# A change to a kernel

A Trainium2 kernel in Tile for eight cores. Each change is traced through the code before it is run; then its result is given, and at the end why.

## The inputs

From the reference program:

~~~python
kernel_name = 'mk_adj_resnorm_d4_adj_r2_50ebd6'
~~~

The reference program's inputs, by name, type and shape, before any split over the cores:

~~~text
x: bfloat16 [2048, 256]
adj: bfloat16 [2048, 2048]
L0_gnn_t: bfloat16 [1]
L0_gnn_weight: bfloat16 [256, 256]
L2_gnn_Wq: bfloat16 [256, 2048]
L2_gnn_Wk: bfloat16 [256, 2048]
L2_gnn_Wv: bfloat16 [256, 2048]
L2_gnn_Wout: bfloat16 [2048, 256]
L3_gnn_weight: bfloat16 [256, 256]
L3_gnn_bias: bfloat16 [256]
~~~

## The kernel

This version passes the check below. Parts that the changes do not touch are left out, as marked.

~~~python
import numpy as np
import ml_dtypes
import concourse.bass as bass
import concourse.tile as tile
from concourse import mybir
BF = mybir.dt.bfloat16
F32 = mybir.dt.float32
ALU = mybir.AluOpType
ACTF = mybir.ActivationFunctionType
GROUPS = [list(range(8))]
EPS = 1e-5
ORD = [(rh, 2 * c2 + cc_) for c2 in range(4) for rh in range(2) for cc_ in range(2)]
ESHIFT = 40.0
INV_LO, INV_HI = 1e-30, 2e-9
def input_shard_spec():
    return {"L2_gnn_Wout": (("core_a", "core_b", "hbm"), None)}
def kernel(tc, ins, outs):
    nc = tc.nc
    out = outs[0]
    ident_np = np.eye(128, dtype=np.float32).astype(ml_dtypes.bfloat16)
    sel_np = np.zeros((128, 2, 4, 128), np.float32)
    for p in range(128):
# ... lines 23 to 28 left out
    def dep(later, earlier):
        tc.add_manual_dep(later.ins, earlier.ins.name,
                          mybir.DependencyInfo(mybir.DependencyClass.Sync, mybir.DependencyReason.DATA),
                          reason="dma order")
    with tc.sbuf_pool(name="sb", bufs=1) as sb, tc.sbuf_pool(name="wk", bufs=3) as wk, \
            tc.psum_pool(name="ps", bufs=1) as ps:
        def T(shape, name, dt=BF, tag=None):
            return sb.tile(shape, dt, name=name, tag=tag or name)
        def bank(tag, dt=F32, bufs=1):
            return ps.tile([128, 512] if dt == F32 else [128, 1024], dt, name=f"bank_{tag}", tag=tag, bufs=bufs)
        pid = nc.sync.partition_id()
        ident = T([128, 128], "ident")
        adjR = [T([128, 2048], f"adjR{t}", tag="r3" + "ab"[t]) for t in range(2)]
        xs = T([128, 2, 8, 256], "xs", tag="r0")
        xo = T([128, 2, 256], "xo")
        W0 = T([128, 2, 256], "W0")
        W3 = T([128, 2, 256], "W3")
        tt = T([128, 1], "tt")
        Wq = T([128, 2, 2048], "Wq")
        Wk = T([128, 2, 2048], "Wk")
        Wv = T([128, 2, 2048], "Wv", tag="r4")
        Wo = T([128, 2, 256], "Wo")
        sel = T([128, 2, 4, 128], "sel")
        biasb = T([128, 256], "biasb")
        adj = ins["adj"]
        x = ins["x"]
        xv = x[:, :].rearrange("(p h c) d -> p h c d", h=2, c=8)
        nc.scalar.dma_start(out=ident[:], in_=ident_d[:, :])
        nc.scalar.dma_start(out=xs[:, 0, 0:4], in_=xv[:, 0, 0:4])
        nc.scalar.dma_start(out=xs[:, 0, 4:6], in_=xv[:, 0, 4:6])
        aown = adj[bass.ds(pid * 256, 256), :].rearrange("(p t) m -> t p m", t=2)
        xown = x[bass.ds(pid * 256, 256), :].rearrange("(p t) m -> p t m", t=2)
        for nt in range(2):
            nc.sync.dma_start(out=adjR[nt][:], in_=aown[nt])
        nc.sync.dma_start(out=xs[:, 0, 6:8], in_=xv[:, 0, 6:8])
        nc.sync.dma_start(out=xs[:, 1], in_=xv[:, 1])
        nc.sync.dma_start(out=tt[:], in_=ins["L0_gnn_t"][None, :].to_broadcast([128, 1]))
        nc.sync.dma_start(out=xo[:], in_=xown)
        nc.sync.dma_start(out=W0[:], in_=ins["L0_gnn_weight"][:, :].rearrange("(k p) e -> p k e", p=128))
        nc.sync.dma_start(out=Wo[:], in_=ins["L2_gnn_Wout"][:, :].rearrange("(k p) e -> p k e", p=128))
        nc.sync.dma_start(out=Wv[:], in_=ins["L2_gnn_Wv"][:, :].rearrange("(k p) e -> p k e", p=128))
        wkv = ins["L2_gnn_Wk"][:, :].rearrange("(k p) e -> p k e", p=128)
        nc.sync.dma_start(out=Wk[:, :, 0:512], in_=wkv[:, :, 0:512])
        wqv = ins["L2_gnn_Wq"][:, :].rearrange("(k p) (v t e) -> t p k v e", p=128, v=4, t=2)
        Wqv = Wq[:].rearrange("p k (v t e) -> p t k v e", v=4, t=2)
        def load_wq(t):
            return [nc.sync.dma_start(out=Wqv[:, t, k], in_=wqv[t][:, k]) for k in range(2)]
        load_wq(0)
        nc.sync.dma_start(out=W3[:], in_=ins["L3_gnn_weight"][:, :].rearrange("(k p) e -> p k e", p=128))
        late1 = [nc.sync.dma_start(out=Wk[:, :, 512:2048], in_=wkv[:, :, 512:2048])] + load_wq(1)
        x1s = T([128, 2, 258], "x1s")
        x1g = [T([128, 8, 258], f"x1g{t}", tag=f"rx{t}") for t in range(2)]
        ETo = T([128, 4, 16, 64], "ETo", tag="r5")
        ETg = [T([128, 8, 16, 64], f"ETg{q}") for q in range(4)]
        recvP = T([128, 8, 256], "recvP")
        recvA = T([128, 4, 256], "recvA")
        recvB = T([128, 4, 256], "recvB")
        x3s = T([128, 2, 256], "x3s")
        x3g = [T([128, w, 256], f"x3g{t}") for t, w in enumerate((8, 4, 4))]
        hs = T([128, 2, 256], "hs")
        cen = T([128, 2, 256], "cen")
        W3c = T([128, 2, 256], "W3c")
# ... lines 91 to 96 left out
        for _ in range(11):
            nc.tensor.matmul(pw[:], lhsT=wz[:, 0:128], rhs=wz[:], start=True, stop=True)
        mhalf = T([128, 2], "mhalf", F32)
        phalf = T([128, 2], "phalf", F32)
# ... lines 101 to 103 left out
        ones2 = T([128, 128], "ones2")
        nc.gpsimd.memset(mhalf[:], -0.5)
        nc.gpsimd.memset(phalf[:], 0.5)
        nc.gpsimd.memset(esh[:], ESHIFT)
        nc.gpsimd.memset(ones[:], 1.0)
        nc.gpsimd.memset(onesf[:], 1.0)
        nc.gpsimd.memset(ones2[:], 1.0)
        nc.gpsimd.memset(x1s[:, :, 256:257], 1.0)
        nc.gpsimd.memset(x1s[:, :, 257:258], 0.0)
        nc.gpsimd.memset(epsb[:], EPS)
        nc.gpsimd.memset(cen[:], -1.0 / 256.0)
        for k in range(2):
            blk = cen[:, k, k * 128:k * 128 + 128]
            nc.gpsimd.tensor_tensor(blk, blk, ident[:], ALU.add)
        ttf = T([128, 1], "ttf", F32)
        omt = T([128, 1], "omt", F32)
        def vec_copy(o, i):
            nc.vector.tensor_copy(o, i)
        def act_copy(o, i):
            nc.scalar.copy(o, i)
        def stats_a(v, lo=0, hi=128):
            st = wk.tile([128, 6], F32, name="ln_st")
            mv = wk.tile([128, 2], F32, name="ln_mv")
            rstd = wk.tile([128, 1], F32, name="ln_rstd")
            nc.vector.bn_stats(st[lo:hi], v)
            nc.vector.bn_aggr(mv[lo:hi], st[lo:hi])
            nc.vector.tensor_scalar(rstd[lo:hi], mv[lo:hi, 1:2], EPS, None, ALU.add)
            def fin():
                nc.gpsimd.tensor_tensor(rstd[lo:hi], rstd[lo:hi], mhalf[lo:hi, 0:1], ALU.pow)
                return mv[lo:hi, 0:1], rstd[lo:hi]
            return fin
        def stats_s(v, lo=0, hi=128, eps=None):
            st = wk.tile([128, 6], F32, name="ln_st")
            mv = wk.tile([128, 2], F32, name="ln_mv")
            rstd = wk.tile([128, 1], F32, name="ln_rstd")
            nc.vector.bn_stats(st[lo:hi], v)
            nc.vector.bn_aggr(mv[lo:hi], st[lo:hi])
            nc.scalar.activation(rstd[lo:hi], mv[lo:hi, 1:2], ACTF.Sqrt, bias=epsb[lo:hi] if eps is None else eps)
            def fin():
                nc.vector.reciprocal(rstd[lo:hi], rstd[lo:hi])
                return mv[lo:hi, 0:1], rstd[lo:hi]
            return fin
        def norm(o, v, m, r):
            return nc.vector.tensor_scalar(o, v, m, r, ALU.subtract, ALU.mult)
        shared = [g[:] for g in x1g] + [e[:] for e in ETg] + [recvP[:], recvA[:], recvB[:]] + [g[:] for g in x3g] + [g[:] for g in yg]
        with tc.collective(replica_groups=GROUPS, shared_outs=shared, sems=17) as cc:
            sem = list(cc.sems)
            def gather(dst, src, pat, **kw):
                s = sem.pop(0)
                r = cc.remote_dma_broadcast_einops(dst, src, remote_sem=s, repeat=pat, **kw)
                cc.wait_inc(s, 16, acquire=[dst])
                return cc.last_trigger
            def exchange(dst, src):
                s = sem.pop(0)
                cc.remote_dma_broadcast_einops(dst, src, remote_sem=s, rearrange="R (S i) j d -> S (R i) j d")
                cc.wait_inc(s, 16, acquire=[dst])
            def exchange_rows(dst, srcs):
                s = sem.pop(0)
                for q, src in enumerate(srcs):
                    cc.remote_dma_broadcast_einops(dst[64 * q:64 * q + 64], src, remote_sem=s, rearrange="R (S i) j d -> S (i j) R d")
                cc.wait_inc(s, 16 * len(srcs), acquire=[dst])
            ET = mybir.EngineType
            with tc.manual_schedule(engines={ET.PE, ET.DVE, ET.Activation, ET.Pool}):
                adjT = T([128, 16, 256], "adjT", tag="rA")
                adjTv = adjT[:].rearrange("p (a r b) n -> p r a b n", a=4, r=2)
                adjTi = adjT[:].rearrange("p (g e k t) n -> p t e g k n", g=2, e=2, k=2)
                cnt = T([128, 2], "cnt", F32)
                rcnt = T([128, 2], "rcnt", F32)
                inc = T([128, 2, 2048], "inc", tag="r2")
                sd = T([128, 2, 128], "sd", tag="x3T")
                sB = T([128, 256], "sB", tag="ys")
                xoT = T([128, 2, 256], "xoT", F32)
                zT = T([128, 2, 256], "zT")
                pz = [bank(f"O{i}") for i in range(4)]
                def adj_tr(nt, rh, ev):
                    pt = bank("A", BF, 3)
                    for c in range(8):
                        nc.tensor.transpose(pt[:, c * 128:c * 128 + 128], adjR[nt][:, 8 * rh + c::16], ident[:])
                    return lambda: ev(adjTv[:, rh, :, :, nt * 128:nt * 128 + 128], pt[:].rearrange("p (a b n) -> p a b n", a=4, b=2))
                def count(nt):
                    nc.vector.tensor_scalar(inc[:, nt, :], adjR[nt][:, :], 0.0, 0.0, ALU.is_gt, ALU.add,
                                            accum_out=cnt[:, nt:nt + 1])
                    nc.vector.tensor_scalar(rcnt[:, nt:nt + 1], cnt[:, nt:nt + 1], 1e-24, None, ALU.max)
                    nc.gpsimd.tensor_tensor(rcnt[:, nt:nt + 1], rcnt[:, nt:nt + 1], mhalf[:, 0:1], ALU.pow)
                def scale_b(pb):
                    for nt in range(2):
                        nc.vector.tensor_scalar(sd[:, nt, :], ident[:], rcnt[:, nt:nt + 1], None, ALU.mult)
                    nc.tensor.matmul(pb, lhsT=ones2[:], rhs=sd[:].rearrange("p t n -> p (t n)"), start=True, stop=True)
                    nc.vector.tensor_copy(sB[:], pb)
                def inc_mask(t):
                    nc.vector.tensor_scalar(incT[t][:].rearrange("p (g e k) n -> p (g e k) n", g=2, e=2),
                                            adjT[:, t::2, :], 0.0, None, ALU.is_gt)
                def inc_half(t, e):
                    return incT[t][:].rearrange("p (g e k) n -> p e g k n", g=2, e=2)[:, e]
                def inc_mul(eng, t, e):
                    for g in range(2):
                        o = inc_half(t, e)[:, g]
                        eng.tensor_tensor(o, o, sB[:, None, :].to_broadcast([128, 2, 256]), ALU.mult)
                def inc_add(eng, t, e):
                    o = inc_half(t, e)
                    for g in range(2):
                        eng.tensor_tensor(o[:, g], o[:, g], adjTi[:, t, e, g], ALU.add)
                def l0(nt, rh, c0=0, c1=8):
                    for c in range(c0, c1):
                        for dt in range(2):
                            nc.tensor.matmul(pz[2 * nt + dt][:, 0:128], lhsT=xs[:, rh, c, dt * 128:dt * 128 + 128],
                                             rhs=adjT[:, ORD.index((rh, c)), nt * 128:nt * 128 + 128],
                                             start=(rh == 0 and c == 0), stop=(rh == 1 and c == 7))
                def z_out(nt):
                    sl = slice(nt * 128, nt * 128 + 128)
                    for dt in range(2):
                        nc.vector.scalar_tensor_tensor(zT[:, dt, sl], pz[2 * nt + dt][:, 0:128], ttf[:], xoT[:, dt, sl], ALU.mult, ALU.add)
                def y_mm(nt):
                    py = bank("M") if nt == 0 else bank("O0")
                    nc.tensor.matmul(py[:, 0:256], lhsT=ident[:], rhs=xo[:, nt, :], start=True, stop=False)
                    for dt in range(2):
                        nc.tensor.matmul(py[:, 0:256], lhsT=zT[:, dt, nt * 128:nt * 128 + 128], rhs=W0[:, dt, :], start=False, stop=(dt == 1))
                    return py
                def exp_adj(q):
                    nc.scalar.activation(ETo[:, q], adjT[:, :, 64 * q:64 * q + 64], ACTF.Exp, scale=2.0, bias=esh[:])
                def mask_adj(q):
                    eq = wk.tile([128, 16, 64], BF, name="eq", bufs=1)
                    nc.vector.tensor_scalar(eq[:], adjT[:, :, 64 * q:64 * q + 64], 0.0, None, ALU.not_equal)
                    nc.vector.tensor_tensor(ETo[:, q], ETo[:, q], eq[:], ALU.mult)
                gat = []
                def send_e(q):
                    for lo, hi in ([(0, 4), (4, 16)] if q == 0 else [(0, 16)]):
                        gat.append(gather(ETg[q][:, :, lo:hi, :], ETo[:, q, lo:hi, :], "R p k i -> S p R k i"))
                WvT = None
                def wvt(c2, ev):
                    pt = bank("A", BF, 3) if c2 < 3 else bank("M", BF)
                    for cc_ in range(2):
                        c = 2 * c2 + cc_
                        for dpt in range(2):
                            for dt in range(2):
                                o = cc_ * 512 + dpt * 256 + dt * 128
                                nc.tensor.transpose(pt[:, o:o + 128],
                                                    Wv[:, dt, c * 256 + dpt * 128:c * 256 + dpt * 128 + 128], ident[:])
                    ev(WvT[:, 2 * c2:2 * c2 + 2], pt[:].rearrange("p (c a b) -> p c a b", c=2, a=2))
                def wvo_at(dt, c2):
                    if c2 < 2:
                        return Wvo[:, dt, c2]
                    return Wv[:, dt, 512 * c2:512 * c2 + 512].rearrange("p (c e) -> p c e", c=2)
                def wvo(c2, dt, pw, ev):
                    for cc_ in range(2):
                        c = 2 * c2 + cc_
                        for dpt in range(2):
                            nc.tensor.matmul(pw[:, cc_ * 256:cc_ * 256 + 256], lhsT=WvT[:, c, dpt, dt * 128:dt * 128 + 128],
                                             rhs=Wo[:, dpt, :], start=(dpt == 0), stop=(dpt == 1))
                    ev(wvo_at(dt, c2), pw[:].rearrange("p (c e) -> p c e", c=2))
                def send_x1(t):
                    for e in range(2):
                        gather(x1g[t][:, 4 * e:4 * e + 4, :], x1s[e::2, t, :], "R (i k) d -> S (R i) k d", sizes={"k": 4})
                e0 = adj_tr(0, 0, act_copy)
                e1 = adj_tr(0, 1, vec_copy)
                e0()
                count(0)
                e1()
                l0(0, 0, 0, 4)
                e2 = adj_tr(1, 0, act_copy)
                e2()
                e3 = adj_tr(1, 1, act_copy)
                e3()
                count(1)
                l0(0, 0, 4, 8)
                l0(1, 0)
                incT = [T([128, 8, 256], f"incT{h}", tag="r3" + "ab"[h]) for h in range(2)]
                inc_mask(0)
                pt = bank("M", BF)
                for dt in range(2):
                    for nt in range(2):
                        nc.tensor.transpose(pt[:, dt * 256 + nt * 128: dt * 256 + nt * 128 + 128],
                                            xo[:, nt, dt * 128:dt * 128 + 128], ident[:])
                pb = bank("A", F32, 3)
                scale_b(pb[:, 0:256])
                nc.vector.tensor_copy(ttf[:], tt[:])
                nc.vector.tensor_scalar(omt[:], ttf[:], -1.0, 1.0, ALU.mult, ALU.add)
                nc.scalar.activation(xoT[:], pt[:, 0:512].rearrange("p (a b) -> p a b", a=2), ACTF.Copy, scale=omt[:])
                inc_mul(nc.vector, 0, 0)
                inc_add(nc.gpsimd, 0, 0)
                l0(0, 1)
                z_out(0)
                exp_adj(0)
                exp_adj(1)
                l0(1, 1, 0, 5)
                y0 = y_mm(0)
                l0(1, 1, 5, 8)
                inc_mul(nc.vector, 0, 1)
                fin0 = stats_a(y0[:, 0:256])
                z_out(1)
                m0, r0 = fin0()
                ln0 = norm(x1s[:, 0, 0:256], y0[:, 0:256], m0, r0)
                send_x1(0)
                WvT = T([128, 8, 2, 256], "WvT", tag="r0")
                wvt(0, act_copy)
                y1 = y_mm(1)
                inc_add(nc.vector, 0, 1)
                fin1 = stats_a(y1[:, 0:256])
                wvt(1, act_copy)
                inc_mask(1)
                m1, r1 = fin1()
                ln1 = norm(x1s[:, 1, 0:256], y1[:, 0:256], m1, r1)
                send_x1(1)
                for d in late1:
                    dep(d, ln1)
                wvt(2, act_copy)
                wvt(3, act_copy)
                for e in range(2):
                    inc_mul(nc.vector, 1, e)
                    inc_add(nc.vector, 1, e)
                Wvo = T([128, 2, 2, 2, 256], "Wvo")
                for dt in range(2):
                    wvo(0, dt, bank(("O3", "O0")[dt]), act_copy)
                exp_adj(2)
                exp_adj(3)
                mask_adj(0)
                send_e(0)
                x2o = T([128, 2, 256], "x2o")
                x2T = T([128, 2, 256], "x2T")
                rdeg = T([128, 2], "rdeg", F32)
                p1 = [bank(f"O{1 + nt}") for nt in range(2)]
                for t in range(2):
                    for e in range(2):
                        for nt in range(2):
                            for k in range(4):
                                nc.tensor.matmul(p1[nt][:, 0:257], lhsT=inc_half(t, e)[:, k % 2, k // 2, nt * 128:nt * 128 + 128],
                                                 rhs=x1g[t][:, 4 * e + k, 0:257], start=(t + e + k == 0), stop=(t + e + k == 5))
                nb = 0
                for c2 in range(1, 3):
                    for dt in range(2):
                        wvo(c2, dt, bank(("O3", "M", "O0")[nb % 3]), act_copy)
                        nb += 1
                lns = []
                for nt in range(2):
                    v = wk.tile([128, 256], F32, name="v")
                    lns.append((v, p1[nt], *[wk.tile([128, w], F32, name=nm) for w, nm in ((6, "ln_st"), (2, "ln_mv"), (1, "ln_rstd"))]))
                def l1_ops(nt):
                    v, p, st, mv, rstd = lns[nt]
                    nc.vector.reciprocal(rdeg[:, nt:nt + 1], p[:, 256:257])
                    yield
                    nc.vector.scalar_tensor_tensor(v[:], p[:, 0:256], rdeg[:, nt:nt + 1], x1s[:, nt, 0:256], ALU.mult, ALU.add)
                    yield
                    nc.vector.bn_stats(st[:], v[:])
                    yield
                    nc.vector.bn_aggr(mv[:], st[:])
                    yield
                    nc.vector.tensor_scalar(rstd[:], mv[:, 1:2], EPS, None, ALU.add)
                    nc.gpsimd.tensor_tensor(rstd[:], rstd[:], mhalf[:, 0:1], ALU.pow)
                    yield
                    norm(x2o[:, nt, :], v[:], mv[:, 0:1], rstd[:])
# ... lines 354 to 358 left out
                def x2_tr(nt):
                    pt = bank("A", BF, 3)
                    for dt in range(2):
                        nc.tensor.transpose(pt[:, dt * 128:dt * 128 + 128], x2o[:, nt, dt * 128:dt * 128 + 128], ident[:])
                    vec_copy(x2T[:, :, nt * 128:nt * 128 + 128], pt[:, 0:256].rearrange("p (a b) -> p a b", a=2))
                x2_tr(0)
                w30 = []
                wvo(3, 0, bank("M"), lambda o, i: w30.append((o, i)))
                x2_tr(1)
                act_copy(*w30[0])
                wvo(3, 1, bank("O3"), act_copy)
                adjC = None
                def center_w_mm():
                    pw = bank("O0")
                    for dt in range(2):
                        for k in range(2):
                            nc.tensor.matmul(pw[:, dt * 256:dt * 256 + 256], lhsT=cen[:, k, dt * 128:dt * 128 + 128],
                                             rhs=W3[:, k, :], start=(k == 0), stop=(k == 1))
                    return lambda: act_copy(W3c[:], pw[:].rearrange("p (a b) -> p a b", a=2))
                KT = [T([128, 8, 256], f"KT{t}", tag="r3" + "ab"[t]) for t in range(2)]
                QT = T([128, 2, 2048], "QT", tag="r2")
                Vp = [T([128, 8, 257], f"Vp{rh}", tag=f"rx{rh}") for rh in range(2)]
                for rh in range(2):
                    nc.gpsimd.memset(Vp[rh][:, :, 256:257], 1.0)
                def proj_t(W, dst, c2, dpt, ev):
                    pk = bank("A", F32, 3)
                    for cc_ in range(2):
                        c = 2 * c2 + cc_
                        for dt in range(2):
                            nc.tensor.matmul(pk[:, cc_ * 256:cc_ * 256 + 256],
                                             lhsT=W[:, dt, c * 256 + dpt * 128:c * 256 + dpt * 128 + 128],
                                             rhs=x2T[:, dt, :], start=(dt == 0), stop=(dt == 1))
                    ev(dst[dpt][:, 2 * c2:2 * c2 + 2, :], pk[:].rearrange("p (c r) -> p c r", c=2))
                def proj_q(q, dpt, ev):
                    pk = bank("A", F32, 3)
                    for v in range(4):
                        c = 2 * v + q // 2
                        for dt in range(2):
                            nc.tensor.matmul(pk[:, v * 128:v * 128 + 128],
                                             lhsT=Wq[:, dt, c * 256 + dpt * 128:c * 256 + dpt * 128 + 128],
                                             rhs=x2T[:, dt, :].rearrange("p (t r h u) -> p h t r u", t=2, r=8, h=2)[:, q % 2],
                                             start=(dt == 0), stop=(dt == 1))
                    ev(QT[:, dpt, q * 512:q * 512 + 512].rearrange("p (x t v) -> p v t x", t=2, v=4),
                       pk[:].rearrange("p (v t x) -> p v t x", v=4, t=2))
                def proj_v(c2, rh, ev):
                    pk = bank("A", F32, 3)
                    for dt in range(2):
                        nc.tensor.matmul(pk[:], lhsT=x2T[:, dt, rh * 128:rh * 128 + 128], rhs=wvo_at(dt, c2), start=(dt == 0), stop=(dt == 1))
                    ev(Vp[rh][:, 2 * c2:2 * c2 + 2, 0:256], pk[:].rearrange("p (c e) -> p c e", c=2))
# ... lines 408 to 419 left out
                def rows(q):
                    return q // 2, 64 * (q % 2), 64 * (q % 2) + 64
                def add_heads(pm, q):
                    rv = recvB if q == 3 else recvA
                    nc.tensor.matmul(pm[:, 0:256], lhsT=ident[:], rhs=x2o[:, 1, :], start=True, stop=False)
                    for j in range(4):
                        nc.tensor.matmul(pm[:, 0:256], lhsT=sel[:, q % 2, j, :], rhs=rv[:, j, :], start=False, stop=(j == 3))
                def add_heads_t(q, pts, ev):
                    b = q - 2
                    rv = recvB if b else recvA
                    rc = slice(64 * b, 64 * b + 64)
                    for dt in range(2):
                        dc = slice(dt * 128, dt * 128 + 128)
                        nc.tensor.matmul(pts[dt], lhsT=x2o[:, 1, dc], rhs=ident[:, rc], start=True, stop=False)
                        for j in range(4):
                            nc.tensor.matmul(pts[dt], lhsT=rv[:, j, dc], rhs=sel[:, b, j, rc], start=False, stop=(j == 3))
                    for dt in range(2):
                        ev(vT[b][:, dt, :], pts[dt])
                def residual(lo, hi, nt, v, m, r):
                    rs = wk.tile([128, 1], F32, name="rs")
                    nc.vector.tensor_tensor(rs[lo:hi], r, sdeg[lo:hi, nt:nt + 1], ALU.mult)
                    norm(x3o[lo:hi, :], v, m, rs[lo:hi])
                    nc.gpsimd.tensor_tensor(xb[lo:hi, nt, :], x3o[lo:hi, :], bs[lo:hi, nt, :], ALU.add)
                def x3_tr(nt, tag, hi=128):
                    pt = bank(tag, BF, 3 if tag == "A" else 1)
                    for dt in range(2):
                        nc.tensor.transpose(pt[:, dt * hi:dt * hi + hi], x3s[0:hi, nt, dt * 128:dt * 128 + 128], ident[0:hi, 0:hi])
                    act_copy(x3T[:, :, 0:hi], pt[:, 0:2 * hi].rearrange("p (a b) -> p a b", a=2))
                def times_w(aT, W, tag, lo=0, hi=128):
                    ph = bank(tag, F32, 3 if tag == "A" else 1)
                    for dt in range(2):
                        nc.tensor.matmul(ph[lo:hi, 0:256], lhsT=aT[:, dt, :], rhs=W[:, dt, :], start=(dt == 0), stop=(dt == 1))
                    return ph
                def send_h(piece):
                    if piece == 0:
                        gather(x3g[0][:], hs[:, 0, :], "R p d -> S p R d")
                    else:
                        gather(x3g[piece][:], hs[64 * piece - 64:64 * piece, 1, :], "R (k i) d -> S (R i) k d", sizes={"k": 4})
# ... lines 458 to 478 left out
                def score(q, n, between=None):
                    rh, c = ORD[n]
                    S = bank("A", F32, 3)
# ... lines 482 to 484 left out
                    ex = wk.tile([128, 512], BF, name="ex")
                    P = wk.tile([128, 512], BF, name="P", bufs=8)
# ... lines 487 to 497 left out
                def range_check(qs):
                    w = 4 * len(qs)
                    r = rsum[:, qs[0]:qs[-1] + 1, :].rearrange("p q j -> p (q j)")
                    nc.vector.scalar_tensor_tensor(bad[:, 0:w], r, INV_LO, r, ALU.max, ALU.not_equal)
                    nc.vector.scalar_tensor_tensor(bad[:, w:2 * w], r, INV_HI, r, ALU.min, ALU.not_equal)
                def count_bad(w, pf):
                    nc.tensor.matmul(pf, lhsT=ones[:], rhs=bad[:, 0:w], start=True, stop=True)
                def unsafe(k):
                    return nc.values_load(flag[0:1, k:k + 1].bitcast(I32), min_val=0, max_val=0x7fffffff)
                Ob = {}
                def pv1(q, n, P, j):
                    rh, c = ORD[n]
                    nc.tensor.matmul(Ob[q][j][:, 0:257], lhsT=P[:, j::4], rhs=Vp[rh][:, c, :], start=(n == 0), stop=(n == 15))
                def pv(q, n, P):
                    if n == 0:
                        Ob[q] = [bank(f"O{j}") for j in range(4)]
                    for j in range(4):
                        pv1(q, n, P, j)
                    if n == 15:
                        for j in range(4):
                            nc.vector.reciprocal(rsum[:, q, j:j + 1], Ob[q][j][:, 256:257])
                        if q == 2:
                            range_check([0, 1, 2])
                        for j in range(4):
                            normalise(q, j)
                def normalise(q, j, dve=None):
                    o = partB[:, j, :] if q == 3 else partA[:, q, j, :]
                    rs = rsum[:, q, j:j + 1]
                    if j % 2 if dve is None else dve:
                        nc.vector.tensor_scalar(o, Ob[q][j][:, 0:256], rs, None, ALU.mult)
                    else:
                        nc.scalar.activation(o, Ob[q][j][:, 0:256], ACTF.Copy, scale=rs)
                def softmax_with_max(q, row, j, late):
                    for r in range(8):
                        nc.sync.dma_start(out=fbA[16 * r:16 * r + 16, 0, :], in_=adj[bass.ds(row + 2 * j + 256 * r, 16, step=8), :])
                    qx = wk.tile([128, 2, 128], BF, name="qx", bufs=1)
# ... lines 534 to 538 left out
                    for b in range(4):
                        S = bank(tag)
# ... lines 541 to 550 left out
                    mx = wk.tile([128, 1], F32, name="mx")
                    sm = wk.tile([128, 1], F32, name="sm")
# ... lines 553 to 563 left out
                    O = bank(tag)
# ... lines 565 to 568 left out
                def add_x3(jt):
                    nc.tensor.matmul(py[jt][:, 0:256], lhsT=ident[:], rhs=xb[:, jt, :], start=False, stop=(jt == 1))
                def agg(jt, piece, lo=0, hi=8):
                    s0, w = ((0, 8), (8, 4), (12, 4))[piece]
                    for k in range(lo, min(w, hi)):
                        nc.tensor.matmul(py[jt][:, 0:256], lhsT=adjC[:, s0 + k, jt::2], rhs=x3g[piece][:, k, :],
                                         start=(piece == 0 and k == 0), stop=(jt == 0 and piece == 2 and k == w - 1))
                w3c_out = center_w_mm()
                for dpt in range(2):
                    proj_t(Wk, KT, 0, dpt, act_copy if dpt else vec_copy)
                for dpt in range(2):
                    proj_q(0, dpt, act_copy if dpt else vec_copy)
                w3c_out()
                for rh in range(2):
                    proj_v(0, rh, act_copy if rh else vec_copy)
                bg = []
                def step():
                    while bg:
                        try:
                            next(bg[0])
                            return
                        except StopIteration:
                            bg.pop(0)
                pend = []
                def check_a():
                    pd = bank("M")
                    for jt in range(2):
                        nc.tensor.matmul(pd[:, jt:jt + 1], lhsT=csum[:, jt::2], rhs=onesf[:], start=True, stop=True)
                    count_bad(24, pd[0:1, 4:28])
                    nc.vector.tensor_reduce(flag[0:1, 0:1], pd[0:1, 4:28], mybir.AxisListType.X, ALU.max)
                    vec_copy(deg[:], pd[:, 0:2])
                    nc.gpsimd.tensor_tensor(dis[:], deg[:], mhalf[:], ALU.pow)
                    nc.gpsimd.tensor_tensor(sdeg[:], deg[:], phalf[:], ALU.pow)
                    nc.gpsimd.tensor_scalar(epsd[:], deg[:], EPS, None, ALU.mult)
                    for nt in range(2):
                        nc.gpsimd.tensor_scalar(bs[:, nt, :], biasb[:], sdeg[:, nt:nt + 1], None, ALU.mult)
                def branch_a():
                    nonlocal fbS, fbA, fbT, PT, hsum
                    fbS = T([128, 2048], "fbS", F32, tag="Wq")
                    fbA = T([128, 2, 2048], "fbA", tag="Wk")
                    fbT = T([128, 2048], "fbT", F32, tag="r0")
                    PT = T([128, 16, 128], "PT", tag="r5")
                    with tc.If(unsafe(0) != 0):
                        with tc.For_i(0, 2, 1) as fq:
                            with tc.For_i(0, 4, 1) as fj:
                                softmax_with_max(fq, fq * 128, fj, False)
                        with tc.For_i(0, 4, 1) as fj:
                            softmax_with_max(2, 1, fj, False)
                    exchange_rows(recvP[:], [partA[:, q] for q in range(2)])
                    exchange(recvA[:], partA[:, 2])
                    hsum = T([128, 4, 256], "hsum", F32, tag="ETg0")
                for q in range(4):
                    for n in range(16):
# ... lines 622 to 624 left out
                        if q == 0 and n in (2, 5, 9):
                            for dpt in range(2):
                                proj_t(Wk, KT, {2: 1, 5: 2, 9: 3}[n], dpt, act_copy if dpt else vec_copy)
                        if q == 0 and n in (3, 6, 10):
                            for rh in range(2):
                                proj_v({3: 1, 6: 2, 10: 3}[n], rh, act_copy if rh else vec_copy)
                        if q == 0 and n == 10:
                            adjC = T([128, 16, 256], "adjC", tag="rA")
                            late = []
                            acol = adj[:, bass.ds(pid * 256, 256)]
                            late.append(nc.sync.dma_start(out=adjC[:, 0:8, :], in_=acol.rearrange("(r p t) j -> t p r j", t=2, p=128)[0]))
                            ahi = acol.rearrange("(r s i t) j -> r t i s j", r=8, t=2, s=8)
                            for r in range(8):
                                late.append(nc.sync.dma_start(out=adjC[16 * r:16 * r + 16, 8:16, :], in_=ahi[r, 1]))
                            late.append(nc.sync.dma_start(out=sel[:], in_=sel_d[:, :].rearrange("p (b j m) -> p b j m", b=2, j=4)))
                            late.append(nc.sync.dma_start(out=biasb[:], in_=ins["L3_gnn_bias"][None, :].to_broadcast([128, 256])))
                            for d in late:
                                dep(d, gat[-1])
                        if q == 0 and n == 15:
                            partA = T([128, 3, 4, 256], "partA", tag="r4")
                        if q < 3 and n in (12, 14):
                            proj_q(q + 1, (n - 12) // 2, vec_copy)
                        if q == 1 and n == 4:
                            csum = T([128, 256], "csum", F32)
                            nc.gpsimd.tensor_tensor(csum[:], adjC[:, 0, :], adjC[:, 1, :], ALU.add)
                            for kt in range(2, 16):
                                nc.gpsimd.tensor_tensor(csum[:], csum[:], adjC[:, kt, :], ALU.add)
                        pend.append((q, n, score(q, n, {(3, 3): check_a, (3, 5): branch_a}.get((q, n)))))
                        if q == 3 and n >= 14:
                            if n == 14:
# ... lines 655 to 662 left out
                        if q == 3 and n == 7:
                            bg.append(tail01())
                        if n < 12:
                            step()
# ... lines 667 to 673 left out
                normalise(3, 2)
                normalise(3, 3, False)
                while bg:
                    step()
                pm2 = bank("M")
                add_heads(pm2, 2)
                range_check([3])
                py = [bank("A", F32, 3), bank("A", F32, 3)]
                pf = bank("A", F32, 3)
                count_bad(8, pf[0:1, 0:8])
                add_heads_t(2, [pm2[:, 256:320], pm2[:, 320:384]], act_copy)
                agg(0, 0, 0, 6)
                normalise(3, 1)
# ... lines 687 to 691 left out
                junk = T([128, 1], "junk", F32)
                nc.scalar.activation(junk[:], epsb[:], ACTF.Sqrt)
                v2 = pm2[0:64, 0:256]
                m2, r2 = stats_a(v2, 0, 64)()
                h2 = times_w(vT[0], W3c, "A", 0, 64)
                nc.vector.tensor_scalar(hs[0:64, 1, :], h2[0:64, 0:256], r2, dis[0:64, 1:2], ALU.mult, ALU.mult)
                agg(0, 0, 6, 8)
                pm3 = bank("O2")
                add_heads(pm3, 3)
                v3 = pm3[64:128, 0:256]
                add_heads_t(3, [bank("O3")[:, 0:64], bank("O1")[:, 0:64]], act_copy)
                h3 = times_w(vT[1], W3c, "O0", 64, 128)
                fin3 = stats_s(v3, 64, 128)
                send_h(1)
                m3, r3 = fin3()
                nc.vector.tensor_scalar(hs[64:128, 1, :], h3[64:128, 0:256], r3, dis[64:128, 1:2], ALU.mult, ALU.mult)
                send_h(2)
                residual(0, 64, 1, v2, m2, r2)
# ... lines 710 to 724 left out
~~~

## The check

Each version is built for the chip and then run in the instruction-level simulator with its race detector on. The run must end, and the outputs must be finite and agree with the reference within bounds. A version can fail by a data race, a semaphore race, a deadlock, NaN or inf, wrong values, a read of memory that it has not written, or a refusal by the build. The simulator fills memory that was never written with NaN and refuses most reads of bytes that still belong to an earlier tile. Tile gives a tile its slot at its first write; tiles of one tag take their slots in the order in which the code first writes them, while other ready work may be reordered; a deadlock over slots is found when the kernel is built.

## Change 1, to the kernel above

~~~diff
--- before.py
+++ after.py
@@ -65,17 +65,19 @@
         nc.sync.dma_start(out=tt[:], in_=ins["L0_gnn_t"][None, :].to_broadcast([128, 1]))
         nc.sync.dma_start(out=xo[:], in_=xown)
         nc.sync.dma_start(out=W0[:], in_=ins["L0_gnn_weight"][:, :].rearrange("(k p) e -> p k e", p=128))
+        wvv = ins["L2_gnn_Wv"][:, :].rearrange("(k p) e -> p k e", p=128)
+        nc.sync.dma_start(out=Wv[:, :, 0:1024], in_=wvv[:, :, 0:1024])
+        nc.sync.dma_start(out=Wv[:, :, 1024:2048], in_=wvv[:, :, 1024:2048])
         nc.sync.dma_start(out=Wo[:], in_=ins["L2_gnn_Wout"][:, :].rearrange("(k p) e -> p k e", p=128))
-        nc.sync.dma_start(out=Wv[:], in_=ins["L2_gnn_Wv"][:, :].rearrange("(k p) e -> p k e", p=128))
         wkv = ins["L2_gnn_Wk"][:, :].rearrange("(k p) e -> p k e", p=128)
         nc.sync.dma_start(out=Wk[:, :, 0:512], in_=wkv[:, :, 0:512])
         wqv = ins["L2_gnn_Wq"][:, :].rearrange("(k p) (v t e) -> t p k v e", p=128, v=4, t=2)
         Wqv = Wq[:].rearrange("p k (v t e) -> p t k v e", v=4, t=2)
         def load_wq(t):
             return [nc.sync.dma_start(out=Wqv[:, t, k], in_=wqv[t][:, k]) for k in range(2)]
-        load_wq(0)
-        nc.sync.dma_start(out=W3[:], in_=ins["L3_gnn_weight"][:, :].rearrange("(k p) e -> p k e", p=128))
-        late1 = [nc.sync.dma_start(out=Wk[:, :, 512:2048], in_=wkv[:, :, 512:2048])] + load_wq(1)
+        late1 = load_wq(0)
+        late1.append(nc.sync.dma_start(out=W3[:], in_=ins["L3_gnn_weight"][:, :].rearrange("(k p) e -> p k e", p=128)))
+        late1.append(nc.sync.dma_start(out=Wk[:, :, 512:2048], in_=wkv[:, :, 512:2048]))
         x1s = T([128, 2, 258], "x1s")
         x1g = [T([128, 8, 258], f"x1g{t}", tag=f"rx{t}") for t in range(2)]
         ETo = T([128, 4, 16, 64], "ETo", tag="r5")
@@ -172,22 +174,27 @@
                 inc = T([128, 2, 2048], "inc", tag="r2")
                 sd = T([128, 2, 128], "sd", tag="x3T")
                 sB = T([128, 256], "sB", tag="ys")
-                xoT = T([128, 2, 256], "xoT", F32)
+                xoT = T([128, 2, 256], "xoT")
+                W0s = T([128, 2, 2, 256], "W0s", tag="recvP")
                 zT = T([128, 2, 256], "zT")
                 pz = [bank(f"O{i}") for i in range(4)]
                 def adj_tr(nt, rh, ev):
                     pt = bank("A", BF, 3)
                     for c in range(8):
                         nc.tensor.transpose(pt[:, c * 128:c * 128 + 128], adjR[nt][:, 8 * rh + c::16], ident[:])
-                    return lambda: ev(adjTv[:, rh, :, :, nt * 128:nt * 128 + 128], pt[:].rearrange("p (a b n) -> p a b n", a=4, b=2))
+                    o, i = adjTv[:, rh, :, :, nt * 128:nt * 128 + 128], pt[:].rearrange("p (a b n) -> p a b n", a=4, b=2)
+                    if isinstance(ev, tuple):
+                        return [lambda h=h, f=f: f(o[:, 2 * h:2 * h + 2], i[:, 2 * h:2 * h + 2]) for h, f in enumerate(ev)]
+                    return lambda: ev(o, i)
                 def count(nt):
                     nc.vector.tensor_scalar(inc[:, nt, :], adjR[nt][:, :], 0.0, 0.0, ALU.is_gt, ALU.add,
                                             accum_out=cnt[:, nt:nt + 1])
                     nc.vector.tensor_scalar(rcnt[:, nt:nt + 1], cnt[:, nt:nt + 1], 1e-24, None, ALU.max)
                     nc.gpsimd.tensor_tensor(rcnt[:, nt:nt + 1], rcnt[:, nt:nt + 1], mhalf[:, 0:1], ALU.pow)
-                def scale_b(pb):
-                    for nt in range(2):
-                        nc.vector.tensor_scalar(sd[:, nt, :], ident[:], rcnt[:, nt:nt + 1], None, ALU.mult)
+                def scale_d(nt):
+                    nc.vector.tensor_scalar(sd[:, nt, :], ident[:], rcnt[:, nt:nt + 1], None, ALU.mult)
+                def scale_b():
+                    pb = bank("A", F32, 3)[:, 0:256]
                     nc.tensor.matmul(pb, lhsT=ones2[:], rhs=sd[:].rearrange("p t n -> p (t n)"), start=True, stop=True)
                     nc.vector.tensor_copy(sB[:], pb)
                 def inc_mask(t):
@@ -195,14 +202,12 @@
                                             adjT[:, t::2, :], 0.0, None, ALU.is_gt)
                 def inc_half(t, e):
                     return incT[t][:].rearrange("p (g e k) n -> p e g k n", g=2, e=2)[:, e]
-                def inc_mul(eng, t, e):
-                    for g in range(2):
-                        o = inc_half(t, e)[:, g]
-                        eng.tensor_tensor(o, o, sB[:, None, :].to_broadcast([128, 2, 256]), ALU.mult)
-                def inc_add(eng, t, e):
-                    o = inc_half(t, e)
-                    for g in range(2):
-                        eng.tensor_tensor(o[:, g], o[:, g], adjTi[:, t, e, g], ALU.add)
+                def inc_mul(eng, t, e, g):
+                    o = inc_half(t, e)[:, g]
+                    eng.tensor_tensor(o, o, sB[:, None, :].to_broadcast([128, 2, 256]), ALU.mult)
+                def inc_add(eng, t, e, g):
+                    o = inc_half(t, e)[:, g]
+                    eng.tensor_tensor(o, o, adjTi[:, t, e, g], ALU.add)
                 def l0(nt, rh, c0=0, c1=8):
                     for c in range(c0, c1):
                         for dt in range(2):
@@ -211,13 +216,15 @@
                                              start=(rh == 0 and c == 0), stop=(rh == 1 and c == 7))
                 def z_out(nt):
                     sl = slice(nt * 128, nt * 128 + 128)
-                    for dt in range(2):
-                        nc.vector.scalar_tensor_tensor(zT[:, dt, sl], pz[2 * nt + dt][:, 0:128], ttf[:], xoT[:, dt, sl], ALU.mult, ALU.add)
-                def y_mm(nt):
-                    py = bank("M") if nt == 0 else bank("O0")
+                    vec_copy(zT[:, 0, sl], pz[2 * nt][:, 0:128])
+                    act_copy(zT[:, 1, sl], pz[2 * nt + 1][:, 0:128])
+                def y_mm(nt, tag):
+                    py = bank(tag)
                     nc.tensor.matmul(py[:, 0:256], lhsT=ident[:], rhs=xo[:, nt, :], start=True, stop=False)
-                    for dt in range(2):
-                        nc.tensor.matmul(py[:, 0:256], lhsT=zT[:, dt, nt * 128:nt * 128 + 128], rhs=W0[:, dt, :], start=False, stop=(dt == 1))
+                    for k, a in enumerate((xoT, zT)):
+                        for dt in range(2):
+                            nc.tensor.matmul(py[:, 0:256], lhsT=a[:, dt, nt * 128:nt * 128 + 128], rhs=W0s[:, k, dt, :],
+                                             start=False, stop=(k + dt == 2))
                     return py
                 def exp_adj(q):
                     nc.scalar.activation(ETo[:, q], adjT[:, :, 64 * q:64 * q + 64], ACTF.Exp, scale=2.0, bias=esh[:])
@@ -254,68 +261,78 @@
                 def send_x1(t):
                     for e in range(2):
                         gather(x1g[t][:, 4 * e:4 * e + 4, :], x1s[e::2, t, :], "R (i k) d -> S (R i) k d", sizes={"k": 4})
-                e0 = adj_tr(0, 0, act_copy)
-                e1 = adj_tr(0, 1, vec_copy)
-                e0()
+                e0a, e0b = adj_tr(0, 0, (act_copy, vec_copy))
+                e1 = adj_tr(0, 1, act_copy)
+                e0a()
+                e0b()
+                e1()
                 count(0)
-                e1()
                 l0(0, 0, 0, 4)
                 e2 = adj_tr(1, 0, act_copy)
                 e2()
-                e3 = adj_tr(1, 1, act_copy)
+                e3 = adj_tr(1, 1, vec_copy)
+                count(1)
+                scale_d(0)
                 e3()
-                count(1)
                 l0(0, 0, 4, 8)
                 l0(1, 0)
                 incT = [T([128, 8, 256], f"incT{h}", tag="r3" + "ab"[h]) for h in range(2)]
+                scale_d(1)
                 inc_mask(0)
-                pt = bank("M", BF)
+                nc.gpsimd.tensor_copy(ttf[:], tt[:])
+                nc.gpsimd.tensor_scalar(omt[:], ttf[:], -1.0, 1.0, ALU.mult, ALU.add)
+                l0(0, 1, 0, 2)
+                scale_b()
+                l0(0, 1, 2, 8)
+                inc_mul(nc.vector, 0, 0, 0)
+                pt = bank("A", BF, 3)
                 for dt in range(2):
                     for nt in range(2):
                         nc.tensor.transpose(pt[:, dt * 256 + nt * 128: dt * 256 + nt * 128 + 128],
                                             xo[:, nt, dt * 128:dt * 128 + 128], ident[:])
-                pb = bank("A", F32, 3)
-                scale_b(pb[:, 0:256])
-                nc.vector.tensor_copy(ttf[:], tt[:])
-                nc.vector.tensor_scalar(omt[:], ttf[:], -1.0, 1.0, ALU.mult, ALU.add)
-                nc.scalar.activation(xoT[:], pt[:, 0:512].rearrange("p (a b) -> p a b", a=2), ACTF.Copy, scale=omt[:])
-                inc_mul(nc.vector, 0, 0)
-                inc_add(nc.gpsimd, 0, 0)
-                l0(0, 1)
+                nc.scalar.activation(W0s[:, 1], W0[:], ACTF.Copy, scale=ttf[:])
+                nc.gpsimd.tensor_scalar(W0s[:, 0], W0[:], omt[:], None, ALU.mult)
                 z_out(0)
-                exp_adj(0)
-                exp_adj(1)
+                act_copy(xoT[:], pt[:, 0:512].rearrange("p (a b) -> p a b", a=2))
                 l0(1, 1, 0, 5)
-                y0 = y_mm(0)
+                y0 = y_mm(0, "M")
                 l0(1, 1, 5, 8)
-                inc_mul(nc.vector, 0, 1)
+                inc_mul(nc.vector, 0, 0, 1)
+                inc_add(nc.gpsimd, 0, 0, 0)
                 fin0 = stats_a(y0[:, 0:256])
                 z_out(1)
+                exp_adj(0)
+                inc_mul(nc.vector, 0, 1, 0)
                 m0, r0 = fin0()
                 ln0 = norm(x1s[:, 0, 0:256], y0[:, 0:256], m0, r0)
                 send_x1(0)
+                inc_mul(nc.vector, 0, 1, 1)
                 WvT = T([128, 8, 2, 256], "WvT", tag="r0")
                 wvt(0, act_copy)
-                y1 = y_mm(1)
-                inc_add(nc.vector, 0, 1)
+                y1 = y_mm(1, "O0")
                 fin1 = stats_a(y1[:, 0:256])
+                inc_add(nc.vector, 0, 0, 1)
+                inc_add(nc.vector, 0, 1, 0)
+                inc_add(nc.vector, 0, 1, 1)
                 wvt(1, act_copy)
-                inc_mask(1)
                 m1, r1 = fin1()
                 ln1 = norm(x1s[:, 1, 0:256], y1[:, 0:256], m1, r1)
                 send_x1(1)
+                inc_mask(1)
                 for d in late1:
                     dep(d, ln1)
                 wvt(2, act_copy)
                 wvt(3, act_copy)
-                for e in range(2):
-                    inc_mul(nc.vector, 1, e)
-                    inc_add(nc.vector, 1, e)
                 Wvo = T([128, 2, 2, 2, 256], "Wvo")
-                for dt in range(2):
-                    wvo(0, dt, bank(("O3", "O0")[dt]), act_copy)
-                exp_adj(2)
-                exp_adj(3)
+                inc_mul(nc.vector, 1, 0, 0)
+                inc_add(nc.gpsimd, 1, 0, 0)
+                inc_mul(nc.vector, 1, 0, 1)
+                inc_add(nc.vector, 1, 0, 1)
+                for g in range(2):
+                    inc_mul(nc.vector, 1, 1, g)
+                    inc_add(nc.vector, 1, 1, g)
+                for q in range(1, 4):
+                    exp_adj(q)
                 mask_adj(0)
                 send_e(0)
                 x2o = T([128, 2, 256], "x2o")
@@ -325,11 +342,11 @@
                 for t in range(2):
                     for e in range(2):
                         for nt in range(2):
-                            for k in range(4):
+                            for k in (0, 2, 1, 3):
                                 nc.tensor.matmul(p1[nt][:, 0:257], lhsT=inc_half(t, e)[:, k % 2, k // 2, nt * 128:nt * 128 + 128],
                                                  rhs=x1g[t][:, 4 * e + k, 0:257], start=(t + e + k == 0), stop=(t + e + k == 5))
                 nb = 0
-                for c2 in range(1, 3):
+                for c2 in range(3):
                     for dt in range(2):
                         wvo(c2, dt, bank(("O3", "M", "O0")[nb % 3]), act_copy)
                         nb += 1
@@ -638,6 +655,7 @@
                                 late.append(nc.sync.dma_start(out=adjC[16 * r:16 * r + 16, 8:16, :], in_=ahi[r, 1]))
                             late.append(nc.sync.dma_start(out=sel[:], in_=sel_d[:, :].rearrange("p (b j m) -> p b j m", b=2, j=4)))
                             late.append(nc.sync.dma_start(out=biasb[:], in_=ins["L3_gnn_bias"][None, :].to_broadcast([128, 256])))
+                            late += load_wq(1)
                             for d in late:
                                 dep(d, gat[-1])
                         if q == 0 and n == 15:
~~~

### Trace

1. The diff, hunk by hunk.
   - Loads: `Wv` (tag r4) comes in two column halves and before `Wo`. `load_wq(0)` and `W3` join `late1`; `load_wq(1)` leaves it.
   - `xoT` becomes BF. A new tile `W0s` [128,2,2,256] has `tag="recvP"`. `adj_tr` may return two evacuations.
   - `scale_b` is split into `scale_d` and `scale_b`. `inc_mul` and `inc_add` take a `g`.
   - `z_out` becomes two copies. `y_mm` uses five matmuls and a tag argument.
   - The issue order of the first layer is rearranged, over bank tags A, M and O0 to O3.
   - The k order in `p1` is (0,2,1,3). `wvo(0, ...)` moves into the loop after `p1`.
   - `load_wq(1)` moves to q=0, n=10 with a dependency on `gat[-1]`.

2. Loads. The `Wv` halves 0:1024 and 1024:2048 cover all columns before `wvt`. In `Wqv`, column block c = 2v+t. `proj_q(q)` uses c = 2v + q//2, so q=0,1 read t=0 and q=2,3 read t=1. `proj_q(2)` is issued at q=1, n=12, after the new load at q=0, n=10. `center_w_mm` and `proj_q(0)` read W3 and t=0 after the late1 loads. Each late1 load waits on `ln1`, which reads neither Wq, W3 nor Wk. No cycle arises there.

3. `e0a` and `e0b`. `pt` is one 2 KiB BF bank. ACT reads a=0:2 and DVE reads a=2:4 of that bank. Could they collide? The Trainium skill's PSUM page counts a read against a read of one bank and quadrant as a collision. Tile's tracker serializes same-bank pairs of two engines within a tensor, and both copies go through the same `pt`. The destination slices are disjoint and together cover a=0:4. Closed.

4. Tag A, three slots. Allocations are adj_tr(0,0), (0,1), (1,0), (1,1), then `scale_b`'s pb, then the xo transposes, then `wvt(0)`. The fourth waits for `e0a` and `e0b`; the fifth for `e1` on ACT; the sixth for `e2`; the seventh for `e3`. `e3` is on DVE after `count(1)` and `scale_d(0)`, which need adjR, `ident`, cnt and Pool's pow. PE reaches pb after `l0(0, 1, 0, 2)`, and needs `scale_d(1)`, which follows `e3`. No circular wait over A.

5. Arithmetic of y. Before: y = xo + (t·pz + (1−t)·xoT)W0. Now `W0s[:, 1]` = t·W0 and `W0s[:, 0]` = (1−t)·W0. The loop pairs k=0 with `xoT` and k=1 with `zT`, which now holds raw pz. The sum is the same apart from bf16 rounding. `stop=(k + dt == 2)` is true only at (1,1). `start=True` is on the ident matmul alone. Pool's tensor_scalar takes SBUF operands; `ttf` and `omt` are F32 [128,1], written on Pool before either use.

6. PSUM banks there. `z_out(0)` reads O0 and O1 after `l0(0, 1, 2, 8)`. `y1` takes O0 after that read. `wvo` rotates O3, M, O0; O3 was last read by `z_out(1)`, M by `ln0` and O0 by `ln1`, all issued before. `p1` uses O1 and O2. These close.

7. Incidence. The calls cover (0,0,0), (0,0,1), (0,1,0), (0,1,1), then (1,0,0), (1,0,1), (1,1,0), (1,1,1), each once with mul and add. Each add follows its mul; where the add is on Pool, the tiles' tracked accesses order it. For k=(0,2,1,3), `start` is at t+e+k=0, the first product; `stop` needs t=e=1, k=3, the last. `incT` reuses adjR's tags, whose last transposes and counts precede each mask.

8. `wvo` moved. For c2=0,1 it writes `Wvo`; for c2=2 it overwrites `Wv[:, dt, 1024:1536]`. All four `wvt` calls, the readers of Wv, are earlier. `WvT` in r0 follows the last read of `xs`, `l0(1, 1, 5, 8)`. Closed.

9. `W0s` in tag recvP. Size: 2·2·256·2 = 2048 bytes, within recvP's 8·256·2 = 4096. `recvP` was made earlier, and `recvP[:]` is in `shared`, given to `tc.collective(... shared_outs=shared ...)` before `W0s` exists. With `sb` at bufs=1 the tag has one slot. Which tile owns it first?

10. Test by peers' writes. `exchange_rows(recvP[:], ...)` on a peer writes this core's recvP. Causally this is late: a peer must have received x1 from all cores, and this core's x1 is sent after `y1` has read `W0s`. So the bytes themselves would not be overwritten too early. That closes a data race.

11. Test by slot ownership. Peers may write a shared output without any local instruction writing it; the local `wait_inc(s, ..., acquire=[dst])` comes after the bytes land. The slot therefore has to be held before the wait, and the only earlier printed line naming recvP is the collective's opening with `shared_outs`. The other shared tags visible, rx0, rx1 and ETg0, have their second tile (`Vp`, `hsum`) only after the shared tile's reads. `sd` and `sB` were put on x3T and ys, not on a receive buffer. `W0s` is the first tile placed in a printed shared tag ahead of the shared tile's use.

12. If the opening takes the slot, `W0s` is second in the tag. `nc.scalar.activation(W0s[:, 1], ...)` must wait for recvP's release, after its last read in the tail. ACT is manually ordered, so `z_out(0)` and everything later on ACT stand behind it. `y_mm` needs W0s, x1 needs y, partA needs x2, and recvP's data needs partA. The wait closes on itself: a slot deadlock at build. If instead the slot is taken only at the acquire, W0s is first and step 10 holds. The printed lines do not state which.

13. tail01, l1_ops and score are partly left out; they do not bear on the order in step 12 beyond reading recvP late.

14. Weighing. Data flow, banks, dependencies and coverage close in steps 2 to 8. The one exposed place is `W0s` in recvP. Because a receive buffer must be owned before peers write it, and `shared_outs` names it at the opening, a deadlock over that single slot is the likelier forecast, with a pass as the alternative.

Verdict before the run: it deadlocks (chance of passing: 42 in 100).

### Result

The version deadlocked.

~~~text
concourse.bass_interp.DeadlockException: Deadlock detected!
Tile W0s_205 (needed by I-322, InstActivation from kernel.py::293) is waiting for a slot of tag 'recvP' of pool 'sb' (bufs=1); all of that tag's slots are held by recvP_145.
If the tiles on a line above must be live at the same time, raise bufs= for their tag or give some of them another tag.
Core 0, ins I-133, InstDMACopy from kernel.py::77 deadlocked waiting for instruction I-405, InstTensorScalarPtr from kernel.py::149 to complete in instruction I-133
Core 0, ins I-134, InstDMACopy from kernel.py::77 deadlocked waiting for instruction I-405, InstTensorScalarPtr from kernel.py::149 to complete in instruction I-134
Core 0, ins I-135, InstDMACopy from kernel.py::79 deadlocked waiting for instruction I-405, InstTensorScalarPtr from kernel.py::149 to complete in instruction I-135
Core 0, ins I-136, InstDMACopy from kernel.py::80 deadlocked waiting for instruction I-405, InstTensorScalarPtr from kernel.py::149 to complete in instruction I-136
Core 0, ins I-325, InstTensorCopy from kernel.py::125 deadlocked waiting for instruction I-322, InstActivation from kernel.py::293 to start in instruction I-325
Core 0, ins I-326, InstTensorCopy from kernel.py::125 deadlocked waiting for instruction I-325, InstTensorCopy from kernel.py::125 to start in instruction I-326
Core 0, ins I-339, InstMatmult from kernel.py::226 deadlocked waiting for instruction I-326, InstTensorCopy from kernel.py::125 to complete in instruction I-339
Core 0, ins I-339, InstMatmult from kernel.py::226 deadlocked waiting for instruction I-323, InstTensorScalarPtr from kernel.py::294 to complete in instruction I-339
Core 0, ins I-340, InstMatmult from kernel.py::226 deadlocked waiting for instruction I-326, InstTensorCopy from kernel.py::125 to complete in instruction I-340
Core 0, ins I-340, InstMatmult from kernel.py::226 deadlocked waiting for instru
~~~

## Trying a fix

Step 12 found it: W0s_205, first written by I-322, lacks a slot in `recvP` (bufs=1), held by recvP_145. W0s needs storage dead until y1. `r2` supplies it: `inc` ends at `count(1)`, and `QT` is written after the first layer.

~~~diff
--- before.py
+++ after.py
@@ -176,5 +176,5 @@
                 sB = T([128, 256], "sB", tag="ys")
                 xoT = T([128, 2, 256], "xoT")
-                W0s = T([128, 2, 2, 256], "W0s", tag="recvP")
+                W0s = T([128, 2, 2, 256], "W0s", tag="r2")
                 zT = T([128, 2, 256], "zT")
                 pz = [bank(f"O{i}") for i in range(4)]
~~~

The 2048 bytes of `W0s` fit the 8192-byte slot of `inc` and `QT`, so no space is added. Its writes now wait only for `count(1)`, ahead of `e3` on the Vector engine; `QT` waits for `y1`, long finished. No cycle arises. The risks are a left-out use of `r2`, a race or slot wait that the deadlock hid, and the bf16 rounding of `W0s` and raw `zT`. A pass is likelier. Chance of passing: 84 in 100.

The patched version passed the check.

The run confirms that `W0s` in `r2` gets its slot, with no race, deadlock or value error appearing behind it; the patched version was not run on a chip. The patch cures the fault for the check and keeps the whole change, and the printed lines show no overlap given up. "Its writes now wait only for `count(1)`" holds for the slot alone: they also wait for `W0`, `ttf` and `omt`. The other hunks passed together, not singly.

## Why change 1 failed

A tile that shares a one-slot tag must not need the slot while a tile holds it whose release depends on the new tile's readers. `bufs=1` on pool `sb` sets the one slot. That the place of `recvP` in `shared_outs` took it is only likely. Before the change no printed line gave that tag a second tile, and `y_mm` read `W0` directly.

On a chip. The build stops while the instructions are being ordered, so no program exists and nothing reaches a chip.

The trace in hindsight. The forecast was right, and for the real cause. Step 12 decided it: `W0s` second in a one-slot tag, with the ACT copy of `z_out(0)` and y behind it; the other copy of `z_out(0)` is on DVE and does not queue there. Steps 6 and 11 contain false statements that do not change the verdict. Step 6 names `ln0` as the last reader of M, but `wvt(3)` takes `bank("M", BF)` after it, so its `act_copy` is the last reader, still issued before `wvo`. Step 11 says that the local `wait_inc` comes after the bytes land, but that call only declares a count and executes nothing: it is this core's later reads and writes of `recvP` that wait. Step 11 also calls the collective's opening the only earlier printed line naming `recvP`, while the lines that name it are its `T(...)` line and the `shared` list that the opening is given.

Step 11 left open which event takes the slot, and step 12 said the printed lines do not state it, so the verdict rested partly on a guess about the builder. The result settles that doubt as far as ownership goes: `recvP` held the slot first. Step 10's argument, that peers could not overwrite the bytes too early, does not matter, because the slot is never granted. The closures of steps 2 to 8 are borne out in their outcome by the patched version, which differs from the failing one in the tag alone.

To carry over. When a new early tile is given the tag of another buffer, such as one listed in a collective's `shared_outs`, check whether that buffer already owns the tag's only slot and whether its release depends on the new tile's readers; harmless byte lifetimes do not help.
